# A change to a kernel

A Trainium2 kernel in raw Bass. Each change is traced through the code before it is run; then its result is given, and at the end why.

## The inputs

From the reference program:

~~~python
kernel_name = 'mk_cond_seq_d1_seqx_r2_8b4419'
_drawn_inputs = setup_inputs
def setup_inputs(seed: int=0):
    np.random.seed(seed)
    _w = jnp.asarray
    def _rec_inputs():
        import jax
        import jax.numpy as jnp
        _rk = jax.random.key(seed)
        x = -0.0003929 + 0.9999 * jax.random.normal(jax.random.fold_in(_rk, 1), (4, 1024, 512), jnp.float32)
        _lenS = 1024 - jax.random.randint(jax.random.fold_in(_rk, 7), (4,), 0, max(1, 1024 // 4) + 1, jnp.int32)
        _lenS2 = 1024 - jax.random.randint(jax.random.fold_in(_rk, 8), (4,), 0, max(1, 1024 // 4) + 1, jnp.int32)
        cond_256 = -0.0209273 + 1.04763 * jax.random.normal(jax.random.fold_in(_rk, 11), (4, 128), jnp.float32)
        return (x, cond_256)
    x, cond_256 = _rec_inputs()
    def _L0_cond_setup():
        import jax, jax.numpy as jnp
        import numpy as np
        EPS = 1e-06
        def act_quant(x):
            scale = 127.0 / jnp.clip(jnp.max(jnp.abs(x), axis=-1, keepdims=True), 1e-05, None)
            return jnp.clip(jnp.round(x * scale), -128.0, 127.0) / scale
        def weight_quant(w):
            scale = 1.0 / jnp.clip(jnp.mean(jnp.abs(w)), 1e-05, None)
            return jnp.clip(jnp.round(w * scale), -1.0, 1.0) / scale
        key = jax.random.key(seed)
        k0, k1, k2, k3, k4 = jax.random.split(key, 5)
        B, S, D, FF, C = (4, 2048, 512, 2048, 128)
        return {'x': jax.random.normal(k0, (B, S, D), jnp.float32), 'cond': jax.random.normal(k1, (B, C), jnp.float32), 'norm_w': jax.random.normal(k2, (D, C), jnp.float32) * 0.02, 'up_w': jax.random.normal(k3, (2 * FF, D), jnp.float32) * 0.02, 'down_w': jax.random.normal(k4, (D, FF), jnp.float32) * 0.02}
    _L0_cond_all = _L0_cond_setup()
    _L0_cond_in = {k: v for k, v in _L0_cond_all.items() if k in ('norm_w', 'up_w', 'down_w')}
    del _L0_cond_all
    return {'x': x, 'cond_256': cond_256, 'L0_cond_norm_w': _L0_cond_in['norm_w'], 'L0_cond_up_w': _L0_cond_in['up_w'], 'L0_cond_down_w': _L0_cond_in['down_w']}
def setup_inputs(seed=0):
    import zlib
    import numpy as np
    out = dict(_drawn_inputs(seed))
    spreads = {}
    factors = {}
    for name, (base, spread) in spreads.items():
        noise = np.random.default_rng([zlib.crc32(name.encode()), seed]).standard_normal(out[name].shape)
        drawn = base * np.exp(spread * noise) if base else spread * noise
        out[name] = jnp.asarray(drawn.astype(out[name].dtype))
    for name, factor in factors.items():
        out[name] = (out[name] * factor).astype(out[name].dtype)
    return out
~~~

## The kernel

This version passes the check below. Parts that the changes do not touch are left out, as marked.

~~~python
import math
from contextlib import ExitStack
import concourse.bass as bass
from concourse import mybir
P = 128
Q = 32
ALU = mybir.AluOpType
ACT = mybir.ActivationFunctionType
F32 = mybir.dt.float32
I32 = mybir.dt.int32
FP16 = mybir.dt.float16
BF16 = mybir.dt.bfloat16
# ... lines 13 to 25 left out
XB11, XT1, XT2, XT3, XB21, XB22, XN4, XB12 = range(8)
NOP = 7
def bass_cond_norm_geglu_bitlinear(
# ... lines 29 to 33 left out
    up_t: bass.AP,
    down_t: bass.AP,
    out: bass.AP,
):
    T, D = x_rows.shape
    NB, _, cols = x_cols.shape
    C, B = cond_t.shape
    J = up_t.shape[0]
    KT = D // P
    TB = T // NB
    HB = TB // 2
    TT = TB // P
    WJ = 2 * KT * P
    WO = NOP * 2 * P
    WA = 4 * 2 * P
    WS = 4 * 2 * P
    WL = WA + WS
    PAD = 2 * P
    XO = NOP * 2 * HB
    PER_B = NB // B
    DC = WJ // D
    ND = J // DC
    NJ = NB * J
    LS = 4
    RS = 4
    NV = 3
    NG = 2
# ... lines 61 to 78 stand in the diff
    def made_at(c, k):
        return made_before(c) + made(c).index(k) + 1
    Q_ORDER = [*range(2, J), 0, 1]
# ... lines 82 to 87 stand in the diff
    NR = 7
    RS_DRAM = 4
    V_FIRST = 2
    NORM_AT = (3, 4, 6, 7)
# ... lines 92 to 98 stand in the diff
    D_START = 11
    HD = D // 2
    NK = J // 2
    K_ORDER = [*range(1, NK), 0]
    PAIR = ((0, 2), (1, 3))
    def d_index(b):
        return b - D_SEVEN[0]
    def d_pairs(b):
        return 2 if b < NB - 2 else 1
    def d_chunk(n, since):
        b, j = divmod(n - since, J)
        b -= 1
        return [(c, p) for c, p, at in ((b, 0, D_START), (b, 1, D_START + 4))
                if c in D_SEVEN and p < d_pairs(c) and j == at]
    def y_row(b, k):
        return PAIR[k // 2][k % 2] if b in D_SEVEN else k
    with ExitStack() as ctx:
# ... lines 116 to 120 left out
        lo_dram = nc.dram_tensor("w_lo_dram", [J, P, WL], FP16, kind="Internal").ap()
        w_hi = sb("w_hi", [P, PAD + J * WO], FP16)
        w_lo = sb("w_lo", [P, LS * WL], FP16)
# ... lines 124 to 128 left out
        xt = sb("xt", [P, KT, TB], F32)
        xs = sb("xs", [P, 2, D], F32)
        res = sb("res", [P, 2, D], F32)
        ta = sb("ta", [P, 2, HB], F32)
        tb = sb("tb", [P, 2, HB], F32)
        x_hi = sb("x_hi", [P, 2 * XO], FP16)
        x_lo = sb("x_lo", [P, 2 * XO], FP16)
        g = sb("g", [P, 3, TB], F32)
        p5 = sb("p5", [P, 2, HB], F32)
# ... lines 138 to 147 left out
        q_last = w_hi[:, 0:J * TB]
# ... lines 149 to 169 left out
        w_scale = sb("w_scale", [P, J], F32)
# ... lines 171 to 187 left out
        ident_top = x_lo[:, XB21 * 2 * HB:XB21 * 2 * HB + P].bitcast(BF16)
# ... lines 189 to 195 left out
        sum_loaded = [sem(f"sum_loaded{k}") for k in range(4)]
        down_sum_loaded = [sem(f"down_sum_loaded{k}") for k in range(4)]
        down_loaded = [sem(f"down_loaded{k}") for k in range(NR)]
        xt_loaded = sem("xt_loaded")
# ... lines 200 to 223 left out
        ws_hi_ready = sem("ws_hi_ready")
        w_ready = sem("w_ready")
        ws_ready = sem("ws_ready")
# ... lines 227 to 241 left out
        t_ready = sem("t_ready")
        x_hi_ready = sem("x_hi_ready")
        x_lo_ready = sem("x_lo_ready")
# ... lines 245 to 250 left out
        val_ready = sem("val_ready")
# ... lines 252 to 278 left out
        def scaled_before(b):
            return sum(1 for k in range(b) if not by_vector(k))
        def dequants(b):
            return sum(TT if by_vector(k) else 1 for k in range(b + 1))
# ... lines 283 to 289 left out
            return {1: 1, 2: 9, 3: J - 1}.get(c, (c - 2) * J + 9) + i
        def xs_tile(c, i):
            return (c - 2) * TT + i - 2
        def y_tile(c, i):
            return c * TT + i
        def operand(k):
            return {
                XB11: xt[:, 0:2, 0:HB],
                XB12: xt[:, 0:2, HB:TB],
                XT1: ta[:],
                XT2: tb[:],
                XT3: xt[:, 0:2, HB:TB],
                XB21: xt[:, 2:4, 0:HB],
                XB22: xt[:, 2:4, HB:TB],
# ... lines 304 to 315 stand in the diff
            place = SUM_PLACE[k]
            if place < 2:
                return sums[:, place * WS:(place + 1) * WS].rearrange("p (a n) -> p a n", a=2)
            half = dw_room[:, J * D // 2:].bitcast(F32)
            return half[:, (place - 2) * WS:(place - 1) * WS].rearrange("p (a n) -> p a n", a=2)
        def sum_loads(k):
            return sum(1 for i in range(k + 1) if SUM_PLACE[i] == SUM_PLACE[k])
        def sum_tile(k):
            return xs[:, k % 2, :].bitcast(FP16)
        def sum_store(k):
            return sum_stored[k % 2], 16 * (k // 2 + 1)
        block = ctx.enter_context(nc.Block())
        @block.sync
        def _(sp):
            def load_up(j):
                if j >= RS:
                    sp.wait_ge(w_ready, j - RS + 1)
                sp.dma_start(raw[j % RS], up_t[j]).then_inc(up_loaded[j % RS], 16)
            def store_lo(j):
                sp.wait_ge(w_ready, j + 1)
                sp.dma_start(lo_dram[j][:, 0:WA], w_lo[:, (j % LS) * WL:(j % LS) * WL + WA]).then_inc(lo_stored[j % LS], 16)
            def load_sum(k):
                user = sum_user(k)
                if user is not None:
                    sp.wait_ge(ws_ready, user + 1)
                elif SUM_PLACE[k] < 2:
# ... lines 342 to 352 stand in the diff
                at = (n % LS) * WL
                if n < 3 * J:
# ... lines 355 to 368 stand in the diff
                if t >= 2:
                    sp.wait_ge(sumsq_ready, TT + t + 1)
                if c > RS_DRAM and i < 2:
                    sp.wait_ge(xn_ready, c * KT)
                if c == 4 and i < 2:
                    stored, count = sum_store(J - 2 + t % 2)
                    sp.wait_ge(stored, count)
                sp.dma_start(xs[:, t % 2, :], x_rows[c][:, i * D:(i + 1) * D]).then_inc(xs_loaded[t % 2], 16)
            def store_rs(c):
                sp.wait_ge(rs_ready, c + 1)
                sp.dma_start(rs_dram[c].rearrange("(p i) -> p i", p=P), rs[:]).then_inc(rs_stored, 16)
            def load_rs(c):
                sp.wait_ge(rs_stored, 16 * (c - RS_DRAM + 1))
                sp.dma_start(xs[:, 0, :], rs_dram[c].unsqueeze(0).to_broadcast([P, P * TT])).then_inc(rs_loaded, 16)
# ... lines 383 to 419 left out
            for half in range(2):
                sp.dma_start(xs_first[:, half * 2 * D:(half + 1) * 2 * D],
                             x_rows[0][:, half * 2 * D:(half + 1) * 2 * D]).then_inc(xs_first_loaded[half], 16)
# ... lines 423 to 428 left out
            for n in range(NJ):
# ... lines 430 to 440 left out
                for k in range(J):
                    if n == SUM_AT[k] - SUM_AHEAD[k]:
                        load_sum(k)
                    if n == SUM_AT[k] + 2:
# ... lines 445 to 464 left out
                if b >= 1 and b - 1 not in D_SEVEN and j in (14, 15):
                    load_res(b - 1, j - 14)
                if b >= 2 and b - 2 not in D_SEVEN and j < 4:
# ... lines 468 to 470 left out
                if b - 1 in D_SEVEN and j == 5:
                    load_res(b - 1, 0)
                    load_res(b - 1, 1)
                if b - 1 in D_SEVEN and j == 15:
                    store_y(b - 1, 0)
                    store_y(b - 1, 1)
                if b - 2 in D_SEVEN and j == 0:
                    load_res(b - 2, 2)
                    load_res(b - 2, 3)
                if b - 2 in D_SEVEN and j == 3:
                    store_y(b - 2, 2)
                    store_y(b - 2, 3)
                if b == NB - 1 and j in (4, 5, 6):
                    if j == 4:
                        sp.wait_ge(x_lo_ready, made_before(NB))
# ... lines 486 to 488 left out
                if n + 3 >= J and n + 3 < NJ:
# ... lines 490 to 492 left out
            for half in range(2):
                sp.wait_ge(y_done, NB * TT + half)
                sp.dma_start(out[NB - 1][:, (TT - 1) * D + half * D // 2:(TT - 1) * D + (half + 1) * D // 2],
                             res_late[5][:, half * D // 2:(half + 1) * D // 2]).then_inc(late_stored, 16)
# ... lines 497 to 500 left out
        def _(pe):
            met = set()
            def product(n, op, xop, bank, half, start=False):
                b, j = divmod(n, J)
                if (b, xop) not in met:
                    met.add((b, xop))
                    pe.wait_ge(x_hi_ready, made_at(b, xop))
                    pe.wait_ge(x_lo_ready, made_at(b, xop))
                to = bank[:, half * HB:(half + 1) * HB]
                for kt in range(2):
                    wh = wb(j) + (op * 2 + kt) * P
                    wl = (n % LS) * WL + PAD + (op * 2 + kt) * P
                    hi, lo = x_part(x_hi, b, xop)[:, kt, :], x_part(x_lo, b, xop)[:, kt, :]
                    pe.matmul(to, w_hi[:, wh:wh + P], hi, start=start and kt == 0, stop=False, skip_group_check=True)
                    pe.matmul(to, w_hi[:, wh:wh + P], lo, start=False, stop=False, skip_group_check=True)
                    last = pe.matmul(to, w_lo[:, wl:wl + P], hi, start=False, stop=(kt == 1), skip_group_check=True)
                return last
            def plain(n, op, xops, bank, start=False):
                b, j = divmod(n, J)
                for xop in xops:
                    if (b, xop) not in met:
                        met.add((b, xop))
                        pe.wait_ge(x_hi_ready, made_at(b, xop))
                        pe.wait_ge(x_lo_ready, made_at(b, xop))
                for kt in range(2):
                    wh = wb(j) + (op * 2 + kt) * P
                    wl = (n % LS) * WL + PAD + (op * 2 + kt) * P
                    xa = (b % 2) * XO + (kt + (0 if XB11 in xops else 2)) * TB
                    hi, lo = x_hi[:, xa:xa + TB], x_lo[:, xa:xa + TB]
                    pe.matmul(bank, w_hi[:, wh:wh + P], hi, start=start and kt == 0, stop=False)
                    pe.matmul(bank, w_hi[:, wh:wh + P], lo, start=False, stop=False)
                    last = pe.matmul(bank, w_lo[:, wl:wl + P], hi, start=False, stop=not start and kt == 1)
                return last
            def direct_first(n):
# ... lines 535 to 541 left out
                if n >= 1:
                    plain(n, OA21, (XB11, XB12), ps_v[:, n % NV, :], start=True)
                if n >= NG:
                    pe.wait_ge(g_ready, n - NG + 1)
                if n >= 1:
                    plain(n, OA11, (XB11, XB12), ps_g[:, n % NG, :], start=True)
                else:
                    product(n, OA21, XB11, ps_v[:, n % NV, :], 0, start=True)
                    product(n, OA11, XB11, ps_g[:, n % NG, :], 0, start=True)
                    turn_peak(1)
                    product(n, OA21, XB12, ps_v[:, n % NV, :], 1)
                    product(n, OA11, XB12, ps_g[:, n % NG, :], 1)
            def direct_second(n):
                if n >= 1:
                    plain(n, OA12, (XB21, XB22), ps_g[:, n % NG, :]).then_inc(gate_ready, 1)
                    plain(n, OA22, (XB21, XB22), ps_v[:, n % NV, :]).then_inc(val_ready, 1)
                else:
                    product(n, OA12, XB21, ps_g[:, n % NG, :], 0)
                    product(n, OA22, XB21, ps_v[:, n % NV, :], 0)
                    product(n, OA12, XB22, ps_g[:, n % NG, :], 1).then_inc(gate_ready, 1)
                    product(n, OA22, XB22, ps_v[:, n % NV, :], 1).then_inc(val_ready, 1)
# ... lines 563 to 569 stand in the diff
                product(n, OA11, XB11, bank, 0, start=True)
                product(n, OS1, XT1, bank, 1).then_inc(pair_ready, 1)
            def second(n):
                pe.wait_ge(pair_copied, 2 * (sevens(n) + 1))
                product(n, OS2, XT2, ps_v[:, n % NV, :], 0).then_inc(u2_ready, 1)
            def third(n):
                pe.wait_ge(g_seeded, sevens(n) + 1)
                product(n, OS3, XT3, ps_v[:, n % NV, :], 0).then_inc(u3_ready, 1)
            def gates(n):
                bank = ps_g[:, n % NG, :]
                product(n, OA12, XB21, bank, 0)
                product(n, OS4, XB22, bank, 1).then_inc(gate_ready, 1)
            def fourth(n):
                pe.wait_ge(v2_ready, sevens(n) + 1)
                product(n, OA22, XN4, ps_v[:, n % NV, :], 0).then_inc(val_ready, 1)
# ... lines 585 to 592 left out
            def keep_busy(count):
                for _ in range(count):
# ... lines 595 to 616 left out
            def down(b, i, part=range(J)):
                r = y_row(b, i)
                if i == 0:
                    pe.wait_ge(q_ready, (b + 1) * J)
                    if b == 0:
                        pe.wait_ge(dw_ready, J)
                if y_tile(b, i) >= 2:
                    pe.wait_ge(y_done, y_tile(b, i) - 1)
                for j in part:
                    last = pe.matmul(ps_y[:, i % 2, :], q[:, j * TB + r * P:j * TB + (r + 1) * P],
                                     dw[:, j * D:(j + 1) * D], start=(j == 0), stop=(j == J - 1))
                if part[-1] == J - 1:
                    last.then_inc(y_ready, 1)
# ... lines 630 to 634 left out
            def d_low(half):
                return ps_y[:, 0, half * HD:(half + 1) * HD]
            def d_high(half):
                return ps_y[:, 1, half * HD:(half + 1) * HD]
# ... lines 639 to 674 left out
            pe.wait_ge(xn_ready, 1)
            keep_busy(10)
            pe.wait_ge(xn_ready, 2)
            keep_busy(10)
            pe.wait_ge(x_hi_ready, 1)
            keep_busy(10)
            pe.wait_ge(w_ready, 1)
            keep_busy(8)
            for n in range(NJ + 1):
                b, j = divmod(n, J)
                seven, seven_before = n < NJ and in_seven(n), n >= 1 and in_seven(n - 1)
                if seven:
                    first_pair(n)
                elif n < NJ:
                    direct_first(n)
# ... lines 690 to 697 stand in the diff
                    d_third(c, p)
                for c, p in d_chunk(n, 3):
                    d_fourth(c, p)
                if seven:
# ... lines 702 to 708 stand in the diff
                if n == NJ:
                    break
                if n == D_AT:
                    pe.wait_ge(d_sum_ready, 1)
                    pe.transpose(ps_y[:, 0, 0:P], d_sum[:].to_broadcast([P, P]), ident[:]).then_inc(d_rows, 1)
                for c in range(1, RS_DRAM):
                    if n == spread_rs_at(c):
                        spread_rs(c)
                for c, p in d_chunk(n, 0):
                    d_pair(c, p)
                for c, p in d_chunk(n, 2):
                    d_gates(c, p)
                if b >= 2 and b - 2 not in D_SEVEN and j < 3:
# ... lines 722 to 728 stand in the diff
            down(NB - 2, 2)
            turn_max(NB - 1)
            down(NB - 2, 3, range(NK))
            spread_scale(NB - 1)
            down(NB - 2, 3, range(NK, J))
            banks = [ps_v[:, 0, :], ps_v[:, 1, :], ps_v[:, 2, :], ps_g[:, 0, 0:D // 2], ps_g[:, 1, 0:D // 2]]
            def last_down(j, i):
                first, end = (0, D) if i < TT - 1 else (0, D // 2) if i == TT - 1 else (D // 2, D)
                k = min(i, TT - 1)
                return pe.matmul(banks[i], q_last[:, j * TB + k * P:j * TB + (k + 1) * P],
                                 dw[:, j * D + first:j * D + end], start=(j == 0), stop=(j == J - 1))
            for j in range(J - 4):
                pe.wait_ge(q_ready, (NB - 1) * J + j + 1)
                for i in range(TT + 1):
                    last_down(j, i)
# ... lines 744 to 750 left out
        def _(act):
            def copies(n):
                act.wait_ge(pair_ready, sevens(n) + 1)
                act.wait_ge(g_ready, n - NG + 1)
                act.copy(ps_g[:, n % NG, 0:HB], ps_v[:, n % NV, 0:HB]).then_inc(pair_copied, 1)
                if sevens(n) >= 2:
                    act.wait_ge(v2_ready, sevens(n) - 1)
                act.copy(p5[:, sevens(n) % 2, :], ps_v[:, n % NV, HB:TB]).then_inc(pair_copied, 1)
# ... lines 759 to 762 left out
            def gelu(n):
# ... lines 764 to 768 left out
                act.activation(g[:, n % 3, :], ps_g[:, n % NG, :], ACT.Gelu,
                               scale=w_unscale[:, n % J:n % J + 1]).then_inc(g_ready, 1)
            def absolute(n):
                b, j = divmod(n, J)
                at = h_home(b, j) * TB
                act.wait_ge(h_ready, n + 1)
                act.activation(g[:, n % 3, :], h[:, at:at + TB], ACT.Abs).then_inc(h_abs_ready, 1)
# ... lines 776 to 786 left out
                    act.wait_ge(xs_third_loaded, 16)
                    tile = xs_third[:, i * D:(i + 1) * D]
                else:
                    t = xs_tile(c, i)
                    act.wait_ge(xs_loaded[t % 2], 16 * (t // 2 + 1))
                    tile = xs[:, t % 2, :]
                act.activation(tile, tile, ACT.Square, accum_out=sumsq[:, i:i + 1]).then_inc(done, 1)
            def order_rs(c):
                act.wait_ge(rs_loaded, 16 * (c - RS_DRAM + 1))
                act.copy(xs[:, 1, :].rearrange("p (i q) -> p i q", i=TT),
                         xs[:, 0, :].rearrange("p (q i) -> p i q", i=TT)).then_inc(rs_rows, 1)
            def high(c, k):
                if k in (XB11, XB12):
                    act.wait_ge(xn_ready, c * KT + 2)
# ... lines 801 to 809 stand in the diff
                if j >= 2:
                    act.wait_ge(w_clamped, j - 1)
                act.activation(w_hi[:, wb(j) - PAD:wb(j) - PAD + WA].bitcast(BF16), raw[j % RS], ACT.Abs,
                               accum_out=peak[:, j % 2:j % 2 + 1]).then_inc(w_peak, 1)
            def weight_high(j):
                act.wait_ge(w_scaled, j + 1)
# ... lines 816 to 825 stand in the diff
                    act.wait_ge(d_summed, k - 1)
                act.activation(res[:, k % 2, :].bitcast(BF16), down_sum_raw[k % 4], ACT.Abs,
                               accum_out=d_sums[:, k:k + 1]).then_inc(d_summed, 1)
            def low_down(k):
                act.wait_ge(d_pass, 2 * k + 2)
                act.activation(dw[:, k * D:(k + 1) * D], down_raw[k % NR], ACT.Copy, bias=-ROUND,
                               saturate=False).then_inc(dw_ready, 1)
            square(0, 0)
            square(0, 1)
            square(0, 2)
            weight_bound(0)
            weight_high(0)
            high(0, XB11)
            high(0, XB12)
            weight_bound(1)
            high(0, XB21)
            high(0, XB22)
            for n in range(NJ + 2):
                b, j = divmod(n, J)
                for c, p in d_chunk(n, 1):
                    d_copies(c, p)
                if n < NJ and in_seven(n):
                    copies(n)
                if b == 0:
                    if j + 1 < J:
                        weight_high(j + 1)
                    if j + 2 < J:
                        weight_bound(j + 2)
                    if n >= 1:
                        gelu(n - 1)
                if n >= 2:
                    absolute(n - 2)
# ... lines 858 to 869 stand in the diff
                if 1 <= b < NB - 1:
                    for k in made(b + 1):
                        if j == (HIGH_EARLY if b < 3 else HIGH_AT)[k]:
                            high(b + 1, k)
                for c in range(1, NB):
                    for i in range(TT):
                        if n == squares_at(c, i):
                            square(c, i)
                for c in range(RS_DRAM, NB):
                    if n == rsqrt_at(c) + rs_away(c) + 2:
                        order_rs(c)
                if 2 <= n < 2 + ND:
                    sum_down(n - 2)
                for k in range(J):
# ... lines 884 to 886 left out
        def _(pool):
# ... lines 888 to 893 left out
            def sum_weights(k):
                a21, a22, a11, a12 = [sum_raw(k)[:, i // 2, (i % 2) * 2 * P:(i % 2 + 1) * 2 * P] for i in range(4)]
                pool.wait_ge(sum_loaded[SUM_PLACE[k]], sum_loads(k) * 16)
# ... lines 897 to 923 left out
            def low_first(k):
                pool.wait_ge(x_hi_ready, made_at(0, k))
                pool.wait_ge(x_lo_ready, made_at(0, k) - 1)
                pool.tensor_tensor(x_part(x_lo, 0, k), operand(k), x_part(x_hi, 0, k),
                                   ALU.subtract).then_inc(x_lo_ready, 1)
            weight_clamp(0)
            weight_unscale(0)
            low_first(XB12)
            weight_clamp(1)
            low_first(XB22)
# ... lines 934 to 946 left out
            def down_terms():
                pool.wait_ge(ws_ready, J)
# ... lines 949 to 958 left out
            def sum_tokens(b, k):
# ... lines 960 to 962 left out
                a11, a21, a22 = [q_parts[:, k, o, half, 0:r] for o, half in ((0, 0), (0, 1), (1, 1))]
# ... lines 964 to 978 left out
            for b in D_SEVEN:
# ... lines 980 to 984 left out
        def _(dve):
            def power_of_two(slot, step, count, top, scale):
                a, p = peak_all[:, slot:slot + 1], p2[:, slot:slot + 1]
                dve.wait_ge(step, count)
                dve.tensor_scalar(p.bitcast(I32), a.bitcast(I32), EXPONENT, None, ALU.bitwise_and).then_inc(step, 1)
                dve.wait_ge(step, count + 1)
                return dve.tensor_scalar(scale.bitcast(I32), p.bitcast(I32), -1.0,
                                         float((254 << 23) + int(math.log2(top)) * (1 << 23)), ALU.mult, ALU.add)
            def weight_scale(j):
                slot = j % 2
                dve.wait_ge(w_rows, j + 1)
                dve.tensor_reduce(peak_all[:, slot:slot + 1], ps_y[:, 1, slot * P:(slot + 1) * P], AX.X,
                                  ALU.max).then_inc(w_step, 1)
                if j >= 2:
                    dve.wait_ge(w_unscaled, 2 * (j - 1))
                power_of_two(slot, w_step, 2 * j + 1, W_TOP, w_scale[:, j:j + 1]).then_inc(w_scaled, 1)
            def weight_low(j):
                dve.wait_ge(w_scaled, j + 1)
                dve.wait_ge(w_hi_ready, j + 1)
                if j >= LS:
                    dve.wait_ge(val_ready, j - LS + 1)
                    dve.wait_ge(lo_stored[j % LS], 16 * (j // LS))
                dve.scalar_tensor_tensor(out=w_lo[:, (j % LS) * WL:(j % LS) * WL + WA], in0=raw[j % RS],
# ... lines 1008 to 1021 stand in the diff
                if c == 0:
                    dve.wait_ge(sumsq_first, TT)
                else:
                    dve.wait_ge(sumsq_ready, c * TT)
                if c >= 1:
                    dve.wait_ge(rs_rows, c)
                dve.tensor_scalar(ms[:], sumsq[:], 1.0 / D, EPS, ALU.mult, ALU.add).then_inc(rs_step, 1)
                dve.wait_ge(rs_step, base + 1)
                dve.tensor_scalar(rs_t[:].bitcast(I32), ms[:].bitcast(I32), 1, None,
                                  ALU.logical_shift_right).then_inc(rs_step, 1)
                dve.wait_ge(rs_step, base + 2)
                dve.tensor_scalar(rs[:].bitcast(I32), rs_t[:].bitcast(I32), -1.0, float(RSQRT_SEED),
                                  ALU.mult, ALU.add).then_inc(rs_step, 1)
                dve.wait_ge(rs_step, base + 3)
# ... lines 1036 to 1038 left out
                    dve.scalar_tensor_tensor(out=rs_t[:], in0=rs_t[:], scalar=-0.5, in1=ms[:],
                                             op0=ALU.mult, op1=ALU.mult).then_inc(rs_step, 1)
                    dve.wait_ge(rs_step, base + 3 * k + 5)
                    last = dve.scalar_tensor_tensor(out=rs[:], in0=rs_t[:], scalar=1.5, in1=rs[:],
                                                    op0=ALU.add, op1=ALU.mult)
                    if k < 2:
                        last.then_inc(rs_step, 1)
                        dve.wait_ge(rs_step, base + 3 * k + 6)
                    else:
                        last.then_inc(rs_ready, 1)
            def norm(c, kt):
                dve.wait_ge(rs_rows, c + 1)
                dve.wait_ge(xt_loaded, (c + 1) * 16)
                at = kt * B + c // PER_B
                rows = ps_m[:] if c < RS_DRAM else xs[:, 1, :]
# ... lines 1054 to 1060 stand in the diff
                        dve.wait_ge(peak_step, (c - 2 - V_FIRST) * PEAK_STEPS + 1)
                    dve.tensor_tensor(ta[:], xt[:, 0:2, HB:TB], xt[:, 0:2, 0:HB], ALU.subtract).then_inc(t_ready, 1)
                elif k == XT2:
                    dve.wait_ge(xn_ready, c * KT + 4)
                    dve.wait_ge(t_ready, before + 1)
                    if by_vector(c - 2):
                        dve.wait_ge(scale_rows, c - 1)
                    dve.tensor_tensor(tb[:], xt[:, 2:4, HB:TB], ta[:], ALU.subtract).then_inc(t_ready, 1)
                elif k == XT3:
                    dve.wait_ge(t_ready, before + 1)
                    dve.tensor_tensor(xt[:, 0:2, HB:TB], xt[:, 2:4, HB:TB], xt[:, 0:2, HB:TB],
                                      ALU.subtract).then_inc(t_ready, 1)
                else:
                    dve.wait_ge(t_ready, before + 2)
                    dve.wait_ge(x_lo_ready, made_at(c, XT1))
                    dve.tensor_tensor(ta[:], xt[:, 2:4, 0:HB], tb[:], ALU.subtract).then_inc(t_ready, 1)
            def low(c, k):
                dve.wait_ge(x_hi_ready, made_at(c, k))
                if (c, k) == (0, XB21):
                    dve.wait_ge(x_lo_ready, made_at(0, XB12))
                dve.tensor_tensor(x_part(x_lo, c, k), operand(k), x_part(x_hi, c, k),
                                  ALU.subtract).then_inc(x_lo_ready, 1)
            def seed_gate(n):
                dve.wait_ge(u2_ready, sevens(n) + 1)
                dve.tensor_tensor(ps_g[:, n % NG, HB:TB], ps_v[:, n % NV, 0:HB], p5[:, sevens(n) % 2, :],
                                  ALU.add).then_inc(g_seeded, 1)
            def second_val(n):
                dve.wait_ge(u3_ready, sevens(n) + 1)
                dve.tensor_tensor(ps_v[:, n % NV, HB:TB], ps_v[:, n % NV, 0:HB], p5[:, sevens(n) % 2, :],
                                  ALU.add).then_inc(v2_ready, 1)
            def hidden(n):
                b, j = divmod(n, J)
                at = h_home(b, j) * TB
                dve.wait_ge(val_ready, n + 1)
# ... lines 1095 to 1099 left out
                dve.scalar_tensor_tensor(out=h[:, at:at + TB], in0=ps_v[:, n % NV, :],
# ... lines 1101 to 1112 left out
            def turn_peaks(b):
                dve.wait_ge(h_max_ready, (b + 1) * J)
                dve.wait_ge(x_hi_ready, made_before(b + 1))
                dve.wait_ge(x_lo_ready, made_before(b + 1))
# ... lines 1117 to 1167 left out
            def quantized(b, j, to):
                at = h_home(b, j) * TB
# ... lines 1170 to 1172 left out
                dve.tensor_tensor(to[:, j * TB:(j + 1) * TB], h[:, at:at + TB], ps_m[:], ALU.mult).then_inc(q_ready, 1)
# ... lines 1174 to 1217 left out
            low(0, XB11)
# ... lines 1219 to 1221 left out
            low(0, XB21)
            for n in range(NJ + 2):
                b, j = divmod(n, J)
                if 1 <= b < NB and j == 2 and not by_vector(b - 1):
                    row_scales(b - 1)
                if b == 0 and 1 <= j < J - 1:
                    weight_scale(j + 1)
                if n >= 2:
                    hidden(n - 2)
                if b == 0:
                    if j + 1 < J:
                        weight_low(j + 1)
                    if n == D_AT:
                        dve.wait_ge(d_summed, ND)
                        dve.tensor_reduce(d_sum[:], d_sums[:], AX.X, ALU.add).then_inc(d_sum_ready, 1)
                    if j == 7:
                        norm(1, 0)
                        norm(1, 1)
# ... lines 1240 to 1257 stand in the diff
                    peak_of(n - 2)
                if b >= 2 and b - 2 not in D_SEVEN and j < 4 and n < NJ:
                    residual(b - 2, j, ps_y[:, j % 2, :])
                for c, p in d_chunk(n, 3):
                    residual(c, 2 * p, ps_y[:, 1, :])
                if n < NJ and in_seven(n):
                    seed_gate(n)
                for c, p in d_chunk(n, 1):
                    d_seed(c, p)
                for c, p in d_chunk(n, 2):
                    d_second_low(c, p)
                for c, p in d_chunk(n, 3):
                    residual(c, 2 * p + 1, ps_y[:, 0, :])
                if 1 <= b < NB and j == 2 and by_vector(b - 1):
                    spread_peaks(b - 1)
# ... lines 1273 to 1284 left out
                                             op0=ALU.mult, op1=ALU.add).then_inc(d_step, 1)
                    dve.wait_ge(d_step, 4)
                    dve.tensor_scalar(d_mean[:], d_total[:], 1.0 / (J * P * D), CLIP, ALU.mult,
                                      ALU.max).then_inc(d_step, 1)
                    dve.wait_ge(d_step, 5)
                    dve.reciprocal(d_scale[:], d_mean[:]).then_inc(d_scale_ready, 1)
                if 1 <= b < NB and j == (11 if by_vector(b - 1) else 5):
                    row_dequant(b - 1)
                if 1 <= b < 3 and j == b - 1:
                    for kt in range(KT):
                        norm(b + 1, kt)
                for k in range(J):
                    if n == SUM_AT[k]:
                        sum_low(k)
                if 1 <= b < NB and j == 1 and by_vector(b - 1):
# ... lines 1300 to 1322 stand in the diff
                        rsqrt(c)
            row_scales(NB - 1)
            row_dequant(NB - 1)
            for j in range(J):
                quantized(NB - 1, j, q_last)
            residual(NB - 2, 2, ps_y[:, 0, :])
            residual(NB - 2, 3, ps_y[:, 1, :])
            for i in range(TT - 1):
                residual(NB - 1, i, ps_v[:, i, :])
            dve.wait_ge(late_loaded[5], 16)
            for half in range(2):
                cols = slice(half * D // 2, (half + 1) * D // 2)
                dve.wait_ge(y_ready, NB * TT + half)
                dve.scalar_tensor_tensor(out=res_late[5][:, cols], in0=ps_g[:, half, 0:D // 2],
                                         scalar=dequant[:, (NB - 1) % 2, TT - 1:TT], in1=res_late[5][:, cols],
                                         op0=ALU.mult, op1=ALU.add).then_inc(y_done, 1)
def kernel(x, cond_256, L0_cond_norm_w, L0_cond_up_w, L0_cond_down_w):
# ... lines 1340 to 1344 left out
    up, down = _np.asarray(L0_cond_up_w), _np.asarray(L0_cond_down_w)
    S0, S1, D = x.shape
    FF = down.shape[1]
    TB, KT, J = 512, D // 128, FF // 128
    rows = x.reshape(S0 * S1, D)
    laid = {
# ... lines 1351 to 1354 left out
        "up_t": up.reshape(2, J, 128, KT, 128).transpose(1, 4, 0, 3, 2).reshape(J, 128, 2 * KT * 128),
        "down_t": down.reshape(D, J, 128).transpose(2, 1, 0).reshape(128, J * D),
# ... lines 1357 to 1367 left out
~~~

## The check

Each version is built for the chip and then run in the instruction-level simulator with its race detector on. The run must end, and the outputs must be finite and agree with the reference within bounds. A version can fail by a data race, a semaphore race, a deadlock, NaN or inf, wrong values, a read of memory that it has not written, or a refusal by the build. The simulator fills memory that was never written with NaN and refuses most reads of bytes that still belong to an earlier tile. The race detector takes semaphore waits and drains, with what follows from them, as order. Queue order serves between TensorE's matmuls and transposes, except in the row-tile case below; on another engine it does not order a compute instruction's write after an earlier compute instruction's read, whatever the distance. It also counts as data races, when nothing orders them, two engines on one PSUM bank and 32-partition quadrant, reads included; two matmuls from different row tiles of one tiling mode into one bank and quadrant; and two Pool instructions in which different Q7 cores both read or both write the same 16 partitions, the cores being counted from each operand's start partition. A wait on an engine's compute instruction covers its earlier compute instructions. Most reads of SBUF or PSUM bytes last written under another tensor's name are refused, padding included.

## Change 1, to the kernel above

~~~diff
--- before.py
+++ after.py
@@ -61,18 +61,24 @@
     assert C == P and TB == 512 and D == 512 and cols == KT * TB and J == 16 and WJ == DC * D and NB == 8
     x_rows = x_rows.rearrange("(b p i) d -> b p (i d)", p=P, i=TT)
     out = out.rearrange("(b p i) d -> b p (i d)", p=P, i=TT)
-    SUM_AT = (20, 21, 22, 23, 24, 25, 26, 27, 28, 30, 31, 32, 33, 36, 37, 38)
+    FIRST = 9
+    N7 = J + FIRST
+    SUM_TILE = [*range(FIRST, J), *range(FIRST)]
+    SUM_POS = {j: k for k, j in enumerate(SUM_TILE)}
+    SUM_AT = range(20, 36)
     SUM_PLACE = (2, 3, 0, 1) * 4
-    SUM_AHEAD = (2, 2, 1) + (2,) * 10 + (4, 4, 4)
+    SUM_AHEAD = (2, 2, 1) + (2,) * 13
     def sum_user(k):
         return max((i for i in range(k) if SUM_PLACE[i] == SUM_PLACE[k]), default=None)
     def in_seven(n):
-        return n >= 2 * J
+        return n >= N7
     def sevens(n):
-        return n - 2 * J
+        return n - N7
     def made(c):
-        if c < 2:
+        if c == 0:
             return (XB11, XB12, XB21, XB22)
+        if c == 1:
+            return (XB11, XB12, XB21, XB22, XT1, XT2, XT3, XN4)
         return (XB11, XT1, XT2, XT3, XB21, XB22, XN4)
     def made_before(c):
         return sum(len(made(k)) for k in range(c))
@@ -82,6 +88,7 @@
     Q_AT = {j: k for k, j in enumerate(Q_ORDER)}
     Q_FIRST = 3
     Q_COUNT = (2,) * 8
+    Q_COUNT_FIRST = (3, 3, 2, 2, 2, 2, 1, 1)
     D_AT = 10
     LOAD_DOWN_AT = (10, 10, 11, 11, 11, 12, 12, 14, 15, 16, 17, 17, 18, 18, 18, 19)
     LOW_DOWN_AT = (12, 13, 14, 15, 15, 16, 16, 16, 17, 17, 18, 18, 18, 19, 19, 20)
@@ -92,7 +99,12 @@
     T_AT = {XT1: 5, XT2: 8, XT3: 11, XN4: 11}
     HIGH_AT = {XB11: 5, XT1: 6, XT2: 9, XT3: 12, XB21: 12, XB22: 12, XN4: 12}
     LOW_AT = {XB11: 9, XT1: 10, XT2: 12, XT3: 13, XB21: 15, XB22: 15, XN4: 15}
-    HIGH_EARLY = {XB11: 2, XT1: 2, XT2: 2, XT3: 2, XB21: 3, XB22: 3, XN4: 3}
+    T_EARLY = {XT1: 3, XT2: 5, XT3: 8, XN4: 11}
+    HIGH_EARLY = {XB11: 3, XT1: 4, XT2: 6, XT3: 9, XB21: 9, XB22: 10, XN4: 12}
+    LOW_EARLY = {XB11: 4, XT1: 8, XT2: 12, XT3: 13, XB21: 14, XB22: 15, XN4: 15}
+    T_FIRST = {XT1: 10, XT2: 10, XT3: 11, XN4: 14}
+    HIGH_FIRST = {XB11: 8, XB12: 8, XB21: 9, XB22: 9, XT1: 11, XT2: 11, XT3: 12, XN4: 15}
+    LOW_FIRST = {XB11: 9, XB12: 9, XB21: 11, XB22: 12, XT1: 12, XT2: 13, XT3: 13, XN4: 17}
     def h_home(b, j):
         return J + j if j < 2 and b % 2 == 1 else j
     D_SEVEN = range(2, NB - 1)
@@ -304,12 +316,21 @@
                 XN4: ta[:],
             }[k]
         def x_part(parts, c, k):
-            if c < 2:
-                at = (c % 2) * XO + (0 if k in (XB11, XB12) else 2) * TB
-                half = 0 if k in (XB11, XB21) else HB
-                return parts[:, at:at + 2 * TB].rearrange("p (a n) -> p a n", a=2)[:, :, half:half + HB]
-            at = ((c % 2) * NOP + k) * 2 * HB
-            return parts[:, at:at + 2 * HB].rearrange("p (a n) -> p a n", a=2)
+            def halves(at):
+                return parts[:, at:at + 2 * TB].rearrange("p (a n) -> p a n", a=2)
+            def slot(half, place):
+                at = (half * NOP + place) * 2 * HB
+                return parts[:, at:at + 2 * HB].rearrange("p (a n) -> p a n", a=2)
+            if k == XN4:
+                return slot(0, 6) if c % 2 == 1 else halves(XO)[:, :, HB:TB]
+            if c < 2 and k in (XB11, XB12, XB21, XB22):
+                first = 0 if k in (XB11, XB21) else HB
+                return halves(c * XO + (0 if k in (XB11, XB12) else 2 * TB))[:, :, first:first + HB]
+            if c % 2 == 0:
+                return slot(0, k)
+            if k == XB11:
+                return halves(XO)[:, :, 0:HB]
+            return slot(1, {XB21: 2, XB22: 3, XT1: 4, XT2: 5, XT3: 6}[k])
         def wb(j):
             return PAD + j * WO
         def sum_raw(k):
@@ -342,11 +363,11 @@
                     sp.wait_ge(dw_ready, J)
                 else:
                     sp.wait_ge(d_summed, ND)
-                sp.dma_start(sum_raw(k), up_t[k].rearrange("p (a n) -> p a n", a=2)).then_inc(sum_loaded[SUM_PLACE[k]], 16)
+                sp.dma_start(sum_raw(k), up_t[SUM_TILE[k]].rearrange("p (a n) -> p a n", a=2)).then_inc(sum_loaded[SUM_PLACE[k]], 16)
             def store_sum(k):
                 stored, _ = sum_store(k)
                 sp.wait_ge(ws_ready, k + 1)
-                sp.dma_start(lo_dram[k][:, WA:WL], sum_tile(k)).then_inc(stored, 16)
+                sp.dma_start(lo_dram[SUM_TILE[k]][:, WA:WL], sum_tile(k)).then_inc(stored, 16)
             def load_lo(n):
                 j = n % J
                 sp.wait_ge(val_ready, n - LS + 1)
@@ -355,14 +376,14 @@
                     sp.wait_ge(lo_stored[j % LS], 16 * (j // LS + 1))
                 if in_seven(n):
                     if n < 3 * J:
-                        stored, count = sum_store(j)
+                        stored, count = sum_store(SUM_POS[j])
                         sp.wait_ge(stored, count)
                     sp.dma_start(w_lo[:, at + PAD:at + WL], lo_dram[j][:, PAD:WL]).then_inc(lo_loaded[n % LS], 16)
                 else:
                     sp.dma_start(w_lo[:, at:at + WA], lo_dram[j][:, 0:WA]).then_inc(lo_loaded[n % LS], 16)
             def load_xt(c):
                 if c >= 1:
-                    sp.wait_ge(x_lo_ready, made_before(c) - (1 if c >= 3 else 0))
+                    sp.wait_ge(x_lo_ready, made_before(c) - (1 if c >= 2 else 0))
                 sp.dma_start(xt[:].rearrange("p k n -> p (k n)"), x_cols[c]).then_inc(xt_loaded, 16)
             def load_xs(c, i):
                 t = xs_tile(c, i)
@@ -563,7 +584,7 @@
             def first_pair(n):
                 pe.wait_ge(lo_loaded[n % LS], 16 * ((n - J) // LS + 1))
                 if n < 3 * J:
-                    pe.wait_ge(ws_ready, n % J + 1)
+                    pe.wait_ge(ws_ready, SUM_POS[n % J] + 1)
                 if n >= NV:
                     pe.wait_ge(h_ready, n - NV + 1)
                 bank = ps_v[:, n % NV, :]
@@ -690,8 +711,8 @@
                 if seven_before:
                     third(n - 1)
                     gates(n - 1)
-                if n == 2 * J:
-                    down(b - 2, 0)
+                if n == N7:
+                    direct_second(n - 1)
                 for c, p in d_chunk(n, 1):
                     d_second(c, p)
                 for c, p in d_chunk(n, 2):
@@ -702,7 +723,7 @@
                     second(n)
                 if seven_before:
                     fourth(n - 1)
-                if n < NJ and not seven:
+                if n + 1 < N7:
                     direct_second(n)
                 if b == 0 and j + 2 < J:
                     turn_peak(j + 2)
@@ -722,7 +743,7 @@
                     down(b - 2, j + 1)
                 if 1 <= b and j == 2 and not by_vector(b - 1):
                     spread_scale(b - 1)
-                if b >= 1 and b - 1 not in D_SEVEN and j == J - 1 and n + 1 != 2 * J:
+                if b >= 1 and b - 1 not in D_SEVEN and j == J - 1:
                     down(b - 1, 0)
                 if 1 <= b and j == 1 and not by_vector(b - 1):
                     turn_max(b - 1)
@@ -801,9 +822,9 @@
                 elif k in (XB21, XB22):
                     act.wait_ge(xn_ready, c * KT + 4)
                 else:
-                    act.wait_ge(t_ready, (c - 2) * 4 + {XT1: 1, XT2: 2, XT3: 3, XN4: 4}[k])
+                    act.wait_ge(t_ready, (c - 1) * 4 + {XT1: 1, XT2: 2, XT3: 3, XN4: 4}[k])
                 if c >= 2:
-                    act.wait_ge(val_ready, (c - 1) * J)
+                    act.wait_ge(val_ready, N7 if (c, k) == (2, XN4) else (c - 1) * J)
                 act.copy(x_part(x_hi, c, k), operand(k)).then_inc(x_hi_ready, 1)
             def weight_bound(j):
                 act.wait_ge(up_loaded[j % RS], (j // RS + 1) * 16)
@@ -816,10 +837,11 @@
                 act.activation(w_hi[:, wb(j) - PAD:wb(j) - PAD + WA], raw[j % RS], ACT.Copy,
                                scale=w_scale[:, j:j + 1]).then_inc(w_hi_ready, 1)
             def sum_high(k):
+                j = SUM_TILE[k]
                 act.wait_ge(s_step, 4 * (k + 1))
-                act.wait_ge(val_ready, J + min(k + 2, J))
-                act.activation(w_hi[:, wb(k) + WA - PAD:wb(k) + WO].rearrange("p (a n) -> p a n", a=2), sum_raw(k), ACT.Copy,
-                               scale=w_scale[:, k:k + 1]).then_inc(ws_hi_ready, 1)
+                act.wait_ge(val_ready, (J if j + 1 < FIRST else 0) + min(j + 2, J))
+                act.activation(w_hi[:, wb(j) + WA - PAD:wb(j) + WO].rearrange("p (a n) -> p a n", a=2), sum_raw(k), ACT.Copy,
+                               scale=w_scale[:, j:j + 1]).then_inc(ws_hi_ready, 1)
             def sum_down(k):
                 act.wait_ge(down_sum_loaded[k % 4], (k // 4 + 1) * 16)
                 if k >= 2:
@@ -858,12 +880,9 @@
                 if 1 <= n < NJ + 1 and b >= 1:
                     gelu(n - 1)
                 if b == 0:
-                    if j == 9:
-                        high(1, XB11)
-                        high(1, XB12)
-                    if j == 10:
-                        high(1, XB21)
-                        high(1, XB22)
+                    for k in made(1):
+                        if j == HIGH_FIRST[k]:
+                            high(1, k)
                 for k in range(J):
                     if n == SUM_AT[k]:
                         sum_high(k)
@@ -1008,14 +1027,15 @@
                                          scalar=w_scale[:, j:j + 1], in1=w_hi[:, wb(j) - PAD:wb(j) - PAD + WA],
                                          op0=ALU.mult, op1=ALU.subtract).then_inc(w_ready, 1)
             def sum_low(k):
+                j = SUM_TILE[k]
                 dve.wait_ge(ws_hi_ready, k + 1)
                 dve.wait_ge(sumsq_ready, 3 * TT)
                 if k >= 2:
                     stored, count = sum_store(k - 2)
                     dve.wait_ge(stored, count)
                 dve.scalar_tensor_tensor(out=sum_tile(k).rearrange("p (a n) -> p a n", a=2), in0=sum_raw(k),
-                                         scalar=w_scale[:, k:k + 1],
-                                         in1=w_hi[:, wb(k) + WA - PAD:wb(k) + WO].rearrange("p (a n) -> p a n", a=2),
+                                         scalar=w_scale[:, j:j + 1],
+                                         in1=w_hi[:, wb(j) + WA - PAD:wb(j) + WO].rearrange("p (a n) -> p a n", a=2),
                                          op0=ALU.mult, op1=ALU.subtract).then_inc(ws_ready, 1)
             def rsqrt(c):
                 base = c * RS_STEPS
@@ -1054,7 +1074,7 @@
                 dve.scalar_tensor_tensor(out=xt[:, kt, :], in0=xt[:, kt, :], scalar=cs[:, at:at + 1], in1=rows,
                                          op0=ALU.mult, op1=ALU.mult).then_inc(xn_ready, 1)
             def difference(c, k):
-                before = (c - 2) * 4
+                before = (c - 1) * 4
                 if k == XT1:
                     dve.wait_ge(xn_ready, c * KT + 2)
                     if by_vector(c - 2):
@@ -1240,18 +1260,16 @@
                     if j == 8:
                         norm(1, 2)
                         norm(1, 3)
-                    if j == 10:
-                        low(1, XB11)
-                        low(1, XB12)
-                    if j == 12:
-                        low(1, XB21)
-                        low(1, XB22)
+                    for k in (XT1, XT2, XT3, XN4):
+                        if j == T_FIRST[k]:
+                            difference(1, k)
                 if 1 <= n < NJ + 1 and in_seven(n - 1):
                     second_val(n - 1)
                 k = j - Q_FIRST
                 tiles = []
-                if 1 <= b < NB and 0 <= k < len(Q_COUNT):
-                    tiles = Q_ORDER[sum(Q_COUNT[:k]):sum(Q_COUNT[:k + 1])]
+                count = Q_COUNT if b > 1 else Q_COUNT_FIRST
+                if 1 <= b < NB and 0 <= k < len(count):
+                    tiles = Q_ORDER[sum(count[:k]):sum(count[:k + 1])]
                 for t in tiles:
                     quantized(b - 1, t, q)
                 if n >= 2:
@@ -1300,23 +1318,15 @@
                     turn_peaks(b - 1)
                 if 1 <= b < NB and j == 1 and by_vector(b - 1):
                     gather_peaks(b - 1)
-                if 1 <= b < 3:
-                    if j == 2:
-                        difference(b + 1, XT1)
-                        difference(b + 1, XT2)
-                        low(b + 1, XB11)
-                        difference(b + 1, XT3)
-                        low(b + 1, XT1)
-                        difference(b + 1, XN4)
-                    if j == 15:
-                        for k in (XT2, XT3, XB21, XB22, XN4):
-                            low(b + 1, k)
-                if 3 <= b < NB - 1:
+                for k in made(1):
+                    if n == LOW_FIRST[k]:
+                        low(1, k)
+                if 1 <= b < NB - 1:
                     for k in (XT1, XT2, XT3, XN4):
-                        if j == T_AT[k]:
+                        if j == (T_EARLY if b < 3 else T_AT)[k]:
                             difference(b + 1, k)
                     for k in made(b + 1):
-                        if j == LOW_AT[k]:
+                        if j == (LOW_EARLY if b < 3 else LOW_AT)[k]:
                             low(b + 1, k)
                 for c in range(1, NB):
                     if n == rsqrt_at(c):
~~~

### Trace

1. Hunks in order.
 - Constants: `FIRST = 9`, `N7 = 25`. The seven-product form starts at tile 25 instead of 32. `SUM_TILE`/`SUM_POS` permute the sum weights and `SUM_AT` is 20..35. `made(1)` grows from four operands to eight.
 - `Q_COUNT_FIRST`, and the tables `T_/HIGH_/LOW_` with `EARLY` and `FIRST`.
 - `x_part`: new homes in `x_hi`/`x_lo`.
 - SP: `load_sum`, `store_sum`, `load_lo` use the permutation; `load_xt` waits for one fewer `x_lo_ready` at c=2.
 - PE: `first_pair`, `direct_second(24)` at n=25, `down(0, 0)` at n=31.
 - ACT: `high` (`t_ready` base, a `val_ready` wait of N7), `sum_high`, the schedule of `high(1, k)`.
 - DVE: `sum_low`, the `t_ready` base, `difference(1, k)`, `low(1, k)`, quantize counts, and the early tables for c=2,3.

2. Is the operand map free of collisions? HB=256, XO=3584, slots are 512 wide. For c=1, XB11/XB12 interleave in XO..XO+1023, XB21/XB22 fill XO+1024..2047, XT1..XT3 are slots 4..6 of half 1, and XN4 is slot (0,6). `plain` reads `(b % 2) * XO + kt*TB`, which matches. c=0 occupies slots 0..3 of half 0; even c≥2 uses slots 0..5, so slot (0,6) belongs to odd XN4 only. Even XN4 takes the XB12 columns of half 1, which tiles 16..24 read. `val_ready, N7 if (c, k) == (2, XN4)` waits for 25, so tile 24 is done. For c=3 the wait is 32, after the last read of XN4 of c=1. Closed for the printed users.

3. Does `sum_high` overwrite live weights? Sums of tile j occupy [j·1792+1024, (j+1)·1792+256), so they cover tile j+1's first 256 columns, which only the direct form uses. j=9 (k=0): waits 11, tile 10 of b=0 done; tile 26 is seven. j=7 (k=14): 16+9=25, tile 24 done. j=8: 10, tile 9 of b=0 done, and tile 25 is seven. j=15: 16. Closed by the `FIRST` test in `sum_high`.

4. Are the sums in time? Position k is produced at n=20+k, stored by SP at 22+k, and `load_lo(25+k)` follows at the end of that same SP trip, waiting `sum_store(SUM_POS[j])`. `load_sum(k)` for k≥4 waits `ws_ready` k-3, produced at n=16+k, against a load at 18+k. k=0 and k=1 use places 2 and 3 and wait `d_summed`; k=2 loads at 21, past the last down load at 19. No cycle.

5. PE at the transition. n=24 runs `direct_first(24)` and no second half, since 25 < 25 is false. n=25 runs `first_pair(25)`, `direct_second(24)`, `second(25)`. `copies(25)` needs `g_ready` 24, that is gelu(23) at ACT trip 24. gelu(24) follows `copies(25)` and needs `gate_ready` 25, which comes from PE before `second(25)`. `sevens(25)` is 0, so counters start at one. Closed.

6. Quantize counts: 3+3+2+2+2+2+1+1 = 16 over j=3..10, so `q_ready` reaches 16 before `down(0, 0)` at n=31. Closed.

7. Order of `made(1)`. ACT: 8: XB11, XB12; 9: XB21, XB22; 11: XT1, XT2; 12: XT3; 15: XN4. DVE lows: 9, 9, 11, 12, 12, 13, 13, 17. Both follow `made(1)`, so `made_at` is right: XT1 is 9, XT3 is 11, XN4 is 12.

8. XT3 rewrites xt[0:2, HB:TB] in place at n=11. Readers are high(1,XB12), low(1,XB12) at n=9 and XT1 at n=10. `dve.wait_ge(t_ready, before + 1)` waits for XT1, which covers the lows of n=9; those waited for ACT's copy. Closed.

9. Does XT1 of c=2 (n=19) overwrite `ta` under low(1,XN4) at n=17? Its own wait is `xn_ready` 10, given by `norm(2, 1)` at n=16, before that low. Between them stand `row_scales(0)` at n=18 and `quantized(0, ...)` at n=19, which reads `ps_m` that PE spreads from those scales. Their waits are partly left out, but the dependency through PE would cover n=17. No finding here.

10. `load_xt(2)` writes all of `xt`. Its new wait is `made_before(2) - (1 if c >= 2 else 0)` = 12-1 = 11. The eleventh increment is low(1,XT3), at DVE n=13. Which reads of xt come later? low(1,XN4) reads `ta`. But `difference(1, XN4)` runs at `T_FIRST[XN4]` = 14 and reads `xt[:, 2:4, 0:HB]`. So the eleventh increment precedes that read in DVE's queue and says nothing about it.

11. Do later batches have the same gap? For c=2 and c=3, `T_EARLY[XN4]` is 11 and the waited-for low is XB22 at 15, so the read is covered. `T_AT` 11 against `LOW_AT` 15 is likewise covered. Only c=1 has the difference after the counted low. Waiting for all 12 would instead meet low(1,XN4) at n=17, behind `norm(2, ·)` at n=16 that needs the load.

12. Could another SP wait order it? The call site of `load_xt` is left out. The load must be issued for norm(2) at DVE n=16. `store_lo(15)` needs `w_ready` 16, which is weight_low(15) at DVE n=14, ahead of the XN4 difference in that trip. `load_lo(18)` at SP trip 15 needs `val_ready` 15; tile 14 rests on `h_ready` 12, DVE n=13. `load_lo(19)` needs 16; tile 15 rests on `h_ready` 13, hidden(12) at DVE n=14, again earlier in the trip. Among the tiles, tile 16 is the first that would cover it, through hidden(13) at DVE n=15, by `load_lo(20)` at SP trip 17. That is late for a load which DVE awaits at n=16, though not a cycle by itself. The down loads up to SP trip 16 wait on ACT passes that show no later DVE step in print. So no printed wait orders the DMA write after the DVE read.

13. Ranking: the first unordered pair is the DMA of `load_xt(2)` into xt[2:4, 0:HB] against the read by `difference(1, XN4)`. If the DMA truly lands first, x of batch 2 enters XN4 of batch 1, but the race detector would object in any case. The remaining doubt is the unseen call site and unseen SP waits. The forecast is a data race.

Verdict before the run: it fails with a data race (chance of passing: 30 in 100).

### Result

The version failed with a data race.

~~~text
RaceCondition: Single-core race (core 0)
READ(xt) without proper synchronization with prior op WRITE(xt) that updates xt_loaded to 48, but this READ only waited on xt_loaded >= 32. The prior op is SDMA packets on HWDGE queue of SP (qSPDynamicHW) engines 0,1,2,3,4,5,6,7,8,9,10,11,12,13,14,15 (#58 on engine 0).
Prior Instruction I-149 :  SP DMACopy wait:S[x_lo_ready]>=11 out=[dt.float32@xt_set:[[2048, 128], [1, 2048]]] in=[dt.float32@in_x_cols_dram_set+524288:[[2048, 128], [1, 2048]]] queue=qSPDynamicHW mode=Copy oob_is_err=True cce_op=AluOpType.bypass single_packet=False ant_dge_precooked=True  update:S[xt_loaded]+=16
Current Instruction I-10048 : DVE TensorTensor wait:S[x_lo_ready]>=9 out=[dt.float32@ta_set:[[512, 128], [1, 512]]] in=[dt.float32@xt_set+1024:[[2048, 128], [512, 2], [1, 256]], dt.float32@tb_set:[[512, 128], [1, 512]]] op=AluOpType.subtract  update:S[t_ready]++1
~~~

## Trying a fix

Step 10 found this fault. I-149 is `load_xt(2)`, waiting `x_lo_ready` 11 and raising `xt_loaded` to 48. I-10048 is `difference(1, XN4)` at n=14, reading `xt[:, 2:4, 0:HB]`. `T_FIRST` puts it behind the counted low; it must come before it.

~~~diff
--- before.py
+++ after.py
@@ -103,5 +103,5 @@
     HIGH_EARLY = {XB11: 3, XT1: 4, XT2: 6, XT3: 9, XB21: 9, XB22: 10, XN4: 12}
     LOW_EARLY = {XB11: 4, XT1: 8, XT2: 12, XT3: 13, XB21: 14, XB22: 15, XN4: 15}
-    T_FIRST = {XT1: 10, XT2: 10, XT3: 11, XN4: 14}
+    T_FIRST = {XT1: 10, XT2: 10, XT3: 11, XN4: 13}
     HIGH_FIRST = {XB11: 8, XB12: 8, XB21: 9, XB22: 9, XT1: 11, XT2: 11, XT3: 12, XN4: 15}
     LOW_FIRST = {XB11: 9, XB12: 9, XB21: 11, XB22: 12, XT1: 12, XT2: 13, XT3: 13, XN4: 17}
~~~

At n=13 the difference runs before `low(1, XT3)`, whose increment is the eleventh, so the load's wait covers it. Its own waits are met: `t_ready` 2 at n=10, `x_lo_ready` 9 at n=12, which also frees `ta` of both XT1 readers. The `t_ready` order is unchanged and SP gains no wait, so no new cycle arises. What remains is a hidden fault, such as the reuse of `ta` at n=19 behind partly unseen waits. Chance of passing: 67 in 100.

The patched version passed the check.

The pass confirms that issuing `difference(1, XN4)` at n=13 orders its read before `load_xt(2)`. It does not show how the patched version behaves on a chip, where it was not run. The patch cures the fault without a new wait and gives up one trip of distance between `difference(1, XT3)` and the XN4 difference. `load_xt` is the other place to mend: `load_xt(2)` could also wait for the four `t_ready` increments of c=1, beside its `x_lo_ready` wait. That was not run, and the call site of `load_xt` is left out, so a cycle through SP's queue is not excluded from the print.

## Why change 1 failed

The rule, from the check's text, is that a wait on an engine's compute instruction covers its earlier compute instructions; it does not cover later ones. In the kernel before the change, c=1 had no XN4 and no difference, and `load_xt(2)` waited for all 8 lows.

A run on a chip could give wrong data: the Trainium skill's architecture page calls unsynchronised concurrent access to the same memory a real hazard. The failing version was not run on a chip.

The trace in hindsight. Step 10 decided it. Step 11's comparison holds: for c=2 the difference is at 11 and the counted XB22 low at 15. Step 12 rested on the left-out `load_xt` call site and partly left-out SP and PE waits; the result settles that no other wait orders the pair.

Step 9, on `ta`, leaned on partly left-out waits. The failing run does not settle it. The patched version keeps `low(1, XN4)` at n=17 and the XT1 difference of c=2 at n=19, and its pass reports no race between them.

To carry over. When a load into a reused buffer waits for a count, find which instruction gives the last counted increment. Check that every earlier use of the buffer, not only those that raise that semaphore, is ordered before that increment or is otherwise ordered before the load, as by another wait that the load's engine passes first.
